# A change to a kernel

A Trainium2 kernel in Tile. Each change is traced through the code before it is run; then its result is given, and at the end why.

## The inputs

The reference program's inputs, by name, type and shape:

~~~text
x: float32 [128, 128, 2048]
itok_B_0_15: int32 [128]
itok_B_8_3872: int32 [128]
L0_cond_weights: float32 [16, 128, 128]
L1_cond_log_dt: float32 [128]
L1_cond_C: float32 [128, 64, 2]
L1_cond_log_A_real: float32 [128, 64]
L1_cond_A_imag: float32 [128, 64]
L1_cond_D: float32 [128]
~~~

## The kernel

This version passes the check below. Lines that stand in the diff are not repeated here, as marked.

~~~python
# ... lines 1 to 5 stand in the diff
from concourse.masks import make_identity
F32 = mybir.dt.float32
FR = mybir.dt.float32r
I32 = mybir.dt.int32
U8 = mybir.dt.uint8
AF = mybir.ActivationFunctionType
ALU = mybir.AluOpType
PSUM = bass.MemoryType.PSUM
DRAM = bass.MemoryType.DRAM
P = 128
NB = 128
T = 2048
SEGS = (4, 4)
# ... lines 19 to 27 stand in the diff
LOG2E = 1.4426950408889634
LN2_HI = 0.693359375
LN2_LO = -2.12194440e-4
def _inv2pi():
    v = 1.0 / (2.0 * math.pi)
    c1 = math.floor(v * 2**14) / 2**14
    c2 = math.floor((v - c1) * 2**26) / 2**26
    return c1, c2, v - c1 - c2
C1, C2, C3 = _inv2pi()
def _body(ctx, tc, x, cond, lens, w0, log_dt, cmat, log_ar, a_im, dvec, out):
    nc = tc.nc
    H = P
    const = ctx.enter_context(tc.tile_pool(name="const", bufs=1))
    dram = ctx.enter_context(tc.tile_pool(name="dram", bufs=1, space=DRAM))
    ps_y = ctx.enter_context(tc.tile_pool(name="ps_y", bufs=1, space=PSUM))
    ps_u = ctx.enter_context(tc.tile_pool(name="ps_u", bufs=2, space=PSUM))
    ps_a = ctx.enter_context(tc.tile_pool(name="ps_a", bufs=4, space=PSUM))
# ... lines 45 to 65 stand in the diff
        return pin(nc.sync.dma_start(*args))
    def mm(*args, **kw):
# ... lines 68 to 73 stand in the diff
            self.nch = 2 * SEGS[s]
            self.bs = P // self.nch
            self.ng = NB // self.bs
            self.banks = self.nch // 4
            self.xb = 8 // self.nch
            self.n = NB * self.banks
            self.at = 0
            self.fetched = 0
            self.xi, self.wb = {}, {}
            self.stage = None
        def fetch(self):
            s, b0 = self.s, self.fetched * self.xb
            if b0 >= NB:
                return
            assert self.fetched <= (self.at // self.banks) // self.xb + 2
            self.fetched += 1
            ts = self.nch * P
            xi = xin_pool.tile([P, self.xb, ts], F32, tag="xi", name=f"xi{s}_{b0}")
            dma(xi, x[b0 : b0 + self.xb, :, SEG0[s] : SEG0[s] + ts].rearrange("b c t -> c b t"))
# ... lines 93 to 102 stand in the diff
            g, bi = divmod(b, self.bs)
            if bi == 0 and half == 0:
                self.stage = self.pools[g % len(self.pools)].tile([P, H, self.nch, self.bs], F32, tag="stage", name=f"stage{self.s}_{g}")
            while self.fetched <= b // self.xb + ahead and self.fetched * self.xb < NB:
                self.fetch()
            ps = ps_a.tile([P, 4, P], F32, tag="aux", name=f"l0_{self.s}_{b}_{half}")
# ... lines 109 to 115 stand in the diff
    stores = []
    def store():
        if stores:
            s, g, stage, k = stores.pop(0)
            q = H // NPIECE
            hs = slice(k * q, (k + 1) * q)
            dma(
                xt_d[s][hs, :, g, :].rearrange("h t n -> t h n"),
                stage[:, hs].rearrange("p h c b -> p h (c b)"),
# ... lines 125 to 146 stand in the diff
        lnf = small("lnf", NB)
        v.tensor_copy(lnf, lni)
        ti = small("ti", T // P, I32)
        nc.gpsimd.iota(ti, [[P, T // P]], base=0, channel_multiplier=1)
        tf = small("tf", T // P)
        v.tensor_copy(tf, ti)
        for s in range(NSEG):
# ... lines 154 to 163 stand in the diff
        cc = small("cc", 2 * NST)
        nc.sync.dma_start(cc, cmat.rearrange("h n r -> h (n r)"))
        la = small("la")
        nc.sync.dma_start(la, log_ar)
        ai = small("ai")
        nc.sync.dma_start(ai, a_im)
        def exp_parts(xv, w, tag):
            n, r, u = (pool.tile([P, 16 * NST], F32, tag="b4", bufs=6, name=f"e{k}_{tag}")[:, :w] for k in range(3))
            v.tensor_scalar(r, xv, -87.0, 88.0, ALU.max, ALU.min)
            v.tensor_scalar(n, r, LOG2E, MAGIC, ALU.mult, ALU.add)
            v.tensor_scalar(n, n, -MAGIC, None, ALU.add)
            v.scalar_tensor_tensor(r, n, -LN2_HI, r, ALU.mult, ALU.add)
            v.scalar_tensor_tensor(r, n, -LN2_LO, r, ALU.mult, ALU.add)
            v.tensor_scalar(u, r, 1.0 / 5040, None, ALU.mult)
            for k in (720, 120, 24, 6, 2):
                v.scalar_tensor_tensor(u, u, 1.0 / k, r, ALU.add, ALU.mult)
            v.scalar_tensor_tensor(r, u, 1.0, r, ALU.add, ALU.mult)
            sc = pool.tile([P, 16 * NST], I32, tag="b4", bufs=6, name=f"i_{tag}")
            v.tensor_scalar(sc[:, :w], n, 127.0, 8388608.0, ALU.add, ALU.mult)
            return r, sc[:, :w].bitcast(F32)
        def rnd(dst, src, grid=1.0):
            v.tensor_scalar(dst, src, MAGIC * grid, None, ALU.add)
            v.tensor_scalar(dst, dst, -MAGIC * grid, None, ALU.add)
        dt = small("dt", 1)
        p_, s_ = exp_parts(ldt, 1, "dt")
        v.scalar_tensor_tensor(dt, p_, 1.0, s_, ALU.add, ALU.mult)
        ea = small("ea")
        p_, s_ = exp_parts(la, NST, "la")
        v.scalar_tensor_tensor(ea, p_, 1.0, s_, ALU.add, ALU.mult)
        re = small("re")
        v.tensor_scalar(re, ea, dt[:, 0:1], -1.0, ALU.mult, ALU.mult)
        th = small("th")
        v.tensor_scalar(th, ai, dt[:, 0:1], None, ALU.mult)
        yield
        th1r = small("th1", NST, FR)
        v.tensor_copy(th1r, th)
        th1 = th1r.bitcast(F32)
        th2 = small("th2")
        v.tensor_sub(th2, th, th1)
        a0 = small("a0")
        a1 = small("a1")
        a2 = small("a2")
        fhi = small("fhi")
        flo = small("flo")
        v.tensor_scalar(a0, th1, C1, None, ALU.mult)
        rnd(a1, a0)
        v.tensor_sub(a0, a0, a1)
        v.tensor_scalar(a1, th2, C1, None, ALU.mult)
        v.scalar_tensor_tensor(a1, th1, C2, a1, ALU.mult, ALU.add)
        v.tensor_scalar(a2, th2, C2, None, ALU.mult)
        v.scalar_tensor_tensor(a2, th, C3, a2, ALU.mult, ALU.add)
        v.tensor_add(fhi, a0, a1)
        rnd(fhi, fhi, 2.0**-12)
        v.tensor_sub(a0, a0, fhi)
        v.tensor_add(a0, a0, a1)
        v.tensor_add(flo, a0, a2)
        yield
        NP9 = 9 * NST
        ang = pool.tile([P, 2, NP9], F32, tag="ang", name="ang")
        g = ang[:, 0, :]
        q = ang[:, 1, :]
        for k in range(9):
            v.tensor_scalar(g[:, k * NST : (k + 1) * NST], fhi, float(2**k), None, ALU.mult)
        rnd(q, g)
        v.tensor_sub(g, g, q)
        for k in range(9):
            gk = g[:, k * NST : (k + 1) * NST]
            v.scalar_tensor_tensor(gk, flo, float(2**k), gk, ALU.mult, ALU.add)
        rnd(q, g)
        v.tensor_sub(g, g, q)
        v.tensor_scalar(q, g, 0.25, None, ALU.add)
        tmp = pool.tile([P, 16 * NST], F32, tag="b4", bufs=6, name="tmp9")[:, :NP9]
        rnd(tmp, q)
        v.tensor_sub(q, q, tmp)
        v.tensor_scalar(ang, ang, 2.0 * math.pi, None, ALU.mult)
        v.tensor_scalar(ang, ang, -3.1415925, 3.1415925, ALU.max, ALU.min)
        yield
        sh = small("sh")
        nc.scalar.activation(sh, g[:, :NST], AF.Sin, scale=0.5)
        nc.scalar.activation(ang, ang, AF.Sin)
        sn, cs = g, q
        rem = pool.tile([P, 16 * NST], F32, tag="b4", bufs=6, name="rem")[:, :NP9]
        for k in range(9):
            v.tensor_scalar(rem[:, k * NST : (k + 1) * NST], re, float(2**k), None, ALU.mult)
        p_, s_ = exp_parts(rem, NP9, "mag")
        er = small("er")
        v.tensor_scalar(a0, s_[:, :NST], -1.0, None, ALU.add)
        v.tensor_mul(a1, p_[:, :NST], s_[:, :NST])
        v.tensor_add(a0, a0, a1)
        v.tensor_mul(a0, a0, cs[:, :NST])
        v.tensor_mul(a1, sh, sh)
        v.scalar_tensor_tensor(er, a1, -2.0, a0, ALU.mult, ALU.add)
        v.scalar_tensor_tensor(rem, p_, 1.0, s_, ALU.add, ALU.mult)
        v.tensor_mul(sn, sn, rem)
        v.tensor_mul(cs, cs, rem)
        yield
        def pw(k):
            return cs[:, k * NST : (k + 1) * NST], sn[:, k * NST : (k + 1) * NST]
# ... lines 262 to 275 stand in the diff
        v.tensor_mul(csr, ni, ai)
        v.tensor_mul(a0, nr, ea)
        v.tensor_sub(csr, csr, a0)
        v.tensor_mul(csi, ni, ea)
        v.tensor_mul(a0, nr, ai)
        v.tensor_add(csi, csi, a0)
        v.tensor_scalar(csi, csi, -1.0, None, ALU.mult)
        v.reciprocal(a1, den)
        v.tensor_mul(csr, csr, a1)
        v.tensor_mul(csi, csi, a1)
        yield
        def cmul(o_r, o_i, x_r, x_i, y_r, y_i, t):
            v.tensor_mul(o_r, x_r, y_r)
            v.tensor_mul(t, x_i, y_i)
            v.tensor_sub(o_r, o_r, t)
            v.tensor_mul(o_i, x_r, y_i)
            v.tensor_mul(t, x_i, y_r)
            v.tensor_add(o_i, o_i, t)
# ... lines 294 to 306 stand in the diff
            v.tensor_copy(o_r[:, 1, :], b_r)
            v.tensor_copy(o_i[:, 1, :], b_i)
            for lev in range(1, 4):
                n = 2**lev
                b_r, b_i = (a[:, None, :].to_broadcast([P, n, NST]) for a in pw(k0 + lev))
                cmul(o_r[:, n : 2 * n, :], o_i[:, n : 2 * n, :], o_r[:, :n, :], o_i[:, :n, :],
                     b_r, b_i, ctmp[:, :n, :])
        powers(gr, gi, 0)
        yield
        powers(hr, hi, 4)
        yield
# ... lines 318 to 324 stand in the diff
                for k in range(4):
                    nc.tensor.transpose(pt[:, k, :], asm[:, k].rearrange("p n r -> p (n r)"), ident)
                nc.scalar.copy(tab[:, :, qd * 4 : qd * 4 + 4].rearrange("p h k -> p k h"), pt)
                yield tab
            if idx is not None:
                nc.sync.dma_start(
                    tab_d[:, :, idx, :].rearrange("g p n -> p g n"),
                    tab.rearrange("p (g h) k -> p g (h k)", h=HG),
                )
        def run_table(holder, *args):
            for tab in emit_table(*args):
                holder[0] = tab
                yield
        hold = [None]
        yield from run_table(hold, 4, ((hr, 2.0), (hi, -2.0)), "a1c")
        a1c = hold[0]
        cmul16((zr, zi), (gr, gi), (csr, csi))
        yield
        yield from run_table(hold, None, ((zr, 1.0), (zi, 1.0)), "cg")
        cg = hold[0]
        zt = pool.tile([P, 127], F32, tag="zt", name="zt")
        v.memset(zt, 0.0)
        nc.sync.dma_start(kp_d[:, 0:127], zt)
        d1 = pool.tile([1, H], F32, tag="d1", name="d1")
        nc.sync.dma_start(d1, dvec.rearrange("(o h) -> o h", o=1))
        v.tensor_scalar(d1, d1, 1.0, None, ALU.add)
        for q4 in range(4):
            kp = ps_u.tile([16, 32, 16], F32, tag="u", name=f"kp{q4}")
            hq = slice(q4 * 32, q4 * 32 + 32)
# ... lines 354 to 360 stand in the diff
            yield
        cmul16((zr, zi), (hr, hi), (cpr, cpi))
        yield
        yield from run_table(hold, 0, ((gr, 1.0), (gr, 1.0)), "gr")
        yield from run_table(hold, 1, ((gi, 1.0), (gi, 1.0)), "gi")
# ... lines 366 to 376 stand in the diff
        nc.scalar.copy(lr, pt[:, 0, :])
        nc.scalar.copy(li, pt[:, 1, :])
        yield
    stage_pool = ctx.enter_context(tc.tile_pool(name="stage", bufs=1))
    with ExitStack() as st:
        stage_pool0 = st.enter_context(tc.tile_pool(name="stage0", bufs=1))
        prep_pool = st.enter_context(tc.tile_pool(name="prep", bufs=1))
        tab_pool = st.enter_context(tc.tile_pool(name="tabp", bufs=2))
        gen = prep(prep_pool, tab_pool)
        next(gen)
        first = First(0, (stage_pool0, stage_pool))
        done = False
        for k in range(first.n):
            first.unit()
            store()
            if k % PACE == 0 and not done and next(gen, 0) == 0:
                done = True
        for _ in gen:
            pass
        for _ in range(2):
            store()
    with ExitStack() as st:
        xs_pool = st.enter_context(tc.tile_pool(name="xs", bufs=3))
        s_pool = st.enter_context(tc.tile_pool(name="st", bufs=2))
        xr_pool = st.enter_context(tc.tile_pool(name="xr", bufs=3))
        o_pool = st.enter_context(tc.tile_pool(name="o", bufs=2))
        w_pool = st.enter_context(tc.tile_pool(name="wts", bufs=2))
        g_pool = st.enter_context(tc.tile_pool(name="gen", bufs=1))
        units = [(s, h) for s in range(NSEG) for h in range(H)]
        U = {}
        def w_load(s, h0):
            if s == 0 and h0 % HG == 0:
# ... lines 409 to 470 stand in the diff
            xr = xr_pool.tile([P, nch, P], F32, tag="xr", name=f"xr{s}_{h}")
            dma(xr, xt_d[s][h])
            U[(*u, "xr")] = xr
        def carry_load(u):
            s, h = u
            sr = s_pool.tile([P, SEGS[s], NB], F32, tag="sr", bufs=3, name=f"sr{s}_{h}")
            if s > 0:
                dma(sr[:, 0, :], car_d[s - 1][h])
            U[(*u, "sr")] = sr
        def split(u):
            s, h = u
            m = SEGS[s]
            bs = P // (2 * m)
# ... lines 484 to 499 stand in the diff
            xp, xh, xl = U[(*u, "x")]
            pu = ps_u.tile([P, SEGS[u[0]], NB], F32, tag="u", name=f"u{u[0]}_{u[1]}")
            puf = pu.rearrange("p c b -> p (c b)")
            ops = [(w["bh"], xh), (w["bh"], xl), (w["bl"], xh)]
            k = 0
            for r in range(2):
                for a, b in ops:
                    mm(puf, a[:, r, :], b[:, r, :], start=k == 0, stop=k == 5, skip_group_check=True)
                    k += 1
            U[(*u, "u")] = pu
        def chain(u, k):
            s, h = u
# ... lines 512 to 528 stand in the diff
            if co is not None:
                dma(car_d[s][h], co)
        def ssplit(u):
            s, h = u
            m = SEGS[s]
            sr = U[(*u, "sr")]
# ... lines 535 to 542 stand in the diff
            xp, xh, xl = U[(*u, "x")]
            if part == 0:
                U[(*u, "y")] = tuple(
                    ps_y.tile([P, SEGS[u[0]], NB], F32, tag=f"y{r}", name=f"y{r}_{u[0]}_{u[1]}") for r in range(2)
                )
            dst, c, r, start = ((0, 0, 0, True), (1, 1, 0, True), (1, 0, 1, False))[part]
            d = U[(*u, "y")][dst].rearrange("p c b -> p (c b)")
            for k, (a, b) in enumerate(((w["th"], xh), (w["th"], xl), (w["tl"], xh))):
                mm(d, a[:, c * P : (c + 1) * P], b[:, r, :], start=start and k == 0, stop=False, skip_group_check=True)
        def cmm(u, par):
            w = U[(*u, "w")]
            sh, sl, k0 = U[(*u, "s")]
            d = U[(*u, "y")][par][:, k0:].rearrange("p c b -> p (c b)")
            for k, (a, b) in enumerate(((w["ch"], sh), (w["ch"], sl), (w["cl"], sh))):
                mm(d, a[:, par * P : (par + 1) * P], b[:, k0:].rearrange("p c b -> p (c b)"),
# ... lines 558 to 564 stand in the diff
            if part >= nch // 2:
                return
            xp = U[(*u, "x")][0]
            if part == 0:
                U[(*u, "o")] = o_pool.tile([P, nch, P], F32, tag="o", name=f"o{s}_{h}")
            if part % 2 == 0:
                U[(*u, "z")] = ps_a.tile([P, 4, P], F32, tag="aux", name=f"z{s}_{h}_{part}")
            o, z = U[(*u, "o")], U[(*u, "z")]
            for k in range(2):
# ... lines 574 to 580 stand in the diff
            dma(out[:, h, SEG0[s] : SEG0[s] + 2 * P * SEGS[s]], o.rearrange("p c t -> p (c t)"))
            for key in ("w", "x", "u", "sr", "s", "y", "o", "z"):
                U.pop((*u, key), None)
        n = len(units)
        def at(i, f, *args):
            if 0 <= i < n:
                f(units[i], *args)
        def pair(i, f):
# ... lines 589 to 608 stand in the diff
            s, h = u
            if h == 0 and s + 1 < NSEG:
                first = First(s + 1, (stage_pool,))
                period = (H - 8) // first.ng
            todo = 0
            if first is not None:
                g, ph = divmod(h, period)
                if g < first.ng:
                    nf = FILL[s]
                    np_ = period - nf
                    if ph < np_:
                        want = NPIECE - (NPIECE * (ph + 1)) // np_
                        while len(stores) > want:
                            store()
                        if ph == np_ - 1:
                            while first.fetched * first.xb < min(NB, first.at // first.banks + 3 * first.xb):
                                first.fetch()
                    else:
                        ph -= np_
                        todo = (32 * (ph + 1)) // nf - (32 * ph) // nf
                else:
                    store()
                    store()
            else:
                store()
                store()
            def l0(left):
                nonlocal todo
                want = (todo_all * left) // 7
                while todo > want:
                    first.unit()
# ... lines 640 to 681 stand in the diff
def kernel(**inputs):
    import numpy as np
    import concourse.bacc as bacc
    from concourse.bass_utils import run_bass_kernel_spmd
    nc = bacc.Bacc("TRN2", target_bir_lowering=False, num_devices=1)
    arrays, args = {}, []
    for name in _INS:
        a = np.ascontiguousarray(inputs[name])
        arrays[f"in_{name}"] = a
        args.append(nc.dram_tensor(f"in_{name}", a.shape, mybir.dt.from_np(a.dtype), kind="ExternalInput").ap())
    args.append(nc.dram_tensor("out_0", (NB, P, T), F32, kind="ExternalOutput").ap())
    with ExitStack() as es:
        tc = es.enter_context(tile.TileContext(nc))
        with ExitStack() as ctx:
            _body(ctx, tc, *args)
    r = run_bass_kernel_spmd(nc, [arrays], core_ids=[0])
    return r.results[0]["out_0"]
~~~

## The check

Each version is built for the chip and then run in the instruction-level simulator with its race detector on. The run must end, and the outputs must be finite and agree with the reference within bounds. A version can fail by a data race, a semaphore race, a deadlock, NaN or inf, wrong values, a read of memory that it has not written, or a refusal by the build. The simulator fills memory that was never written with NaN and refuses most reads of bytes that still belong to an earlier tile. Tile gives a tile its slot at its first write; tiles of one tag take their slots in the order in which the code first writes them, while other ready work may be reordered; a deadlock over slots is found when the kernel is built.

## Change 1, to the kernel above

~~~diff
--- before.py
+++ after.py
@@ -1,5 +1,5 @@
 import math
-from contextlib import ExitStack
+from contextlib import ExitStack, nullcontext
 import concourse.bass as bass
 import concourse.tile as tile
 from concourse import mybir
@@ -19,9 +19,13 @@
 NSEG = len(SEGS)
 HG = 8
 NPIECE = 16
+NREP = 32
 FILL = (4, 4)
 PRIO = 200
 PACE = 4
+GEN1 = 5
+PINS = "av"
+SWAP = [k ^ 1 for k in range(32)]
 NST = 64
 SEG0 = [2 * P * sum(SEGS[:k]) for k in range(NSEG)]
 MAGIC = 12582912.0
@@ -45,21 +49,21 @@
     xin_pool = ctx.enter_context(tc.tile_pool(name="xin", bufs=3))
     wb_pool = ctx.enter_context(tc.tile_pool(name="wb", bufs=4))
     xt_d = [dram.tile([H, P, n, P], F32, name=f"xt{s}") for s, n in enumerate(2 * m for m in SEGS)]
-    wp_d = dram.tile([16 * P, P], F32, name="wp_d")
     kp_d = dram.tile([H, 383], F32, name="kp_d")
-    rep_d = [dram.tile([P, HG, 383], F32, name=f"rep{g}") for g in range(H // HG)]
+    rep_d = [dram.tile([NREP, HG, 383], F32, name=f"rep{g}") for g in range(H // HG)]
     tab_d = dram.tile([H // HG, P, 6, HG * 16], F32, name="tab_d")
     car_d = [dram.tile([H, P, NB], F32, name=f"car{s}") for s in range(NSEG - 1)]
     ident = const.tile([P, P], F32, name="ident")
     make_identity(nc, ident)
-    rotm = const.tile([P, P], F32, name="rotm")
     lr = const.tile([P, H], F32, name="lr")
     li = const.tile([P, H], F32, name="li")
     mask = [const.tile([P, 2, m, NB], U8, name=f"mask{s}") for s, m in enumerate(SEGS)]
-    gidx = const.tile([P, NB], I32, name="gidx")
+    gidx = const.tile([1, NB], I32, name="gidx")
+    wsb = const.tile([P, 16, P], F32, name="wsb")
     def bcast(src, n):
         return bass.AP(tensor=src.tensor, offset=src.offset, ap=[[0, P], [1, n]])
     pinned = [False]
+    picks = []
     def pin(ins):
         return tc.keep_in_program_order(ins) if pinned[0] else ins
     def dma(*args):
@@ -68,6 +72,14 @@
         return pin(nc.tensor.matmul(*args, **kw))
     def tr(*args):
         return pin(nc.tensor.transpose(*args))
+    def acopy(*args):
+        return pina(nc.scalar.copy(*args))
+    def vec(op, *args):
+        return pinv(getattr(nc.vector, op)(*args))
+    def pina(ins):
+        return tc.keep_in_program_order(ins) if pinned[0] and "a" in PINS else ins
+    def pinv(ins):
+        return tc.keep_in_program_order(ins) if pinned[0] and "v" in PINS else ins
     class First:
         def __init__(self, s, pools):
             self.s, self.pools = s, pools
@@ -93,10 +105,11 @@
             for k in range(self.xb):
                 b = b0 + k
                 wb = wb_pool.tile([P, P], F32, tag="wb", name=f"wb{s}_{b}")
-                nc.gpsimd.indirect_dma_start(
-                    out=wb[:, :], out_offset=None, in_=wp_d[:, :],
-                    in_offset=bass.IndirectOffsetOnAxis(ap=gidx[:, b : b + 1], axis=0),
-                )
+                with tc.issue_after(picks[-4].ins) if len(picks) >= 4 else nullcontext():
+                    at = nc.gpsimd.value_load(gidx[0:1, b : b + 1], min_val=0, max_val=15 * P)
+                    picks.append(
+                        pin(nc.gpsimd.tensor_copy(wb, wsb.rearrange("p k d -> p (k d)")[:, bass.ds(at, P)]))
+                    )
                 self.xi[b], self.wb[b] = xi[:, k], wb
         def unit(self, ahead=2):
             b, half = divmod(self.at, self.banks)
@@ -109,7 +122,7 @@
             for k in range(4):
                 c = half * 4 + k
                 mm(ps[:, k, :], self.xi[b][:, c * P : (c + 1) * P], self.wb[b], start=True, stop=True)
-            nc.scalar.copy(self.stage[:, :, half * 4 : half * 4 + 4, bi].rearrange("p d c -> p c d"), ps)
+            acopy(self.stage[:, :, half * 4 : half * 4 + 4, bi].rearrange("p d c -> p c d"), ps)
             self.at += 1
             if bi == self.bs - 1 and half == self.banks - 1:
                 stores.extend((self.s, g, self.stage, k) for k in range(NPIECE))
@@ -125,22 +138,12 @@
             )
     def prep(pool, tabp):
         v = nc.vector
-        def small(name, w=NST, dt=F32):
-            return pool.tile([P, w], dt, tag=name, name=name)
-        ci = small("ci", NB, I32)
-        nc.sync.dma_start(ci, bcast(cond, NB))
-        cf = small("cf", NB)
-        v.tensor_copy(cf, ci)
-        pi = small("pi", 1, I32)
-        nc.gpsimd.iota(pi, [[0, 1]], base=0, channel_multiplier=1)
-        pf = small("pf", 1)
-        v.tensor_copy(pf, pi)
-        v.tensor_scalar(cf, cf, 128.0, pf[:, 0:1], ALU.mult, ALU.add)
-        v.tensor_copy(gidx, cf)
-        wt = tabp.tile([P, 16, P], F32, tag="tab", name="wt")
-        nc.sync.dma_start(wt, w0.rearrange("k c d -> c k d"))
-        v.tensor_tensor(wt, wt, ident[:, None, :].to_broadcast([P, 16, P]), ALU.add)
-        nc.sync.dma_start(wp_d.rearrange("(k c) d -> c k d", c=P), wt)
+        def small(name, w=NST, dt=F32, tag=None):
+            return pool.tile([P, w], dt, tag=tag or name, name=name)
+        nc.sync.dma_start(wsb, w0.rearrange("k c d -> c k d"))
+        v.tensor_tensor(wsb, wsb, ident[:, None, :].to_broadcast([P, 16, P]), ALU.add)
+        nc.sync.dma_start(gidx, cond.rearrange("(o b) -> o b", o=1))
+        v.tensor_scalar(gidx, gidx, P, None, ALU.mult)
         yield
         lni = small("ci2", NB, I32)
         nc.sync.dma_start(lni, bcast(lens, NB))
@@ -154,10 +157,6 @@
             for c in range(2 * SEGS[s]):
                 k = SEG0[s] // P + c
                 v.tensor_scalar(mask[s][:, c % 2, c // 2, :], lnf, tf[:, k : k + 1], None, ALU.is_gt)
-        idp = ident.rearrange("p (n r) -> p n r", r=2)
-        rop = rotm.rearrange("p (n r) -> p n r", r=2)
-        v.tensor_copy(rop[:, :, 1], idp[:, :, 0])
-        v.tensor_scalar(rop[:, :, 0], idp[:, :, 1], -1.0, None, ALU.mult)
         yield
         ldt = small("ldt", 1)
         nc.sync.dma_start(ldt, log_dt.rearrange("(h o) -> h o", o=1))
@@ -262,14 +261,17 @@
         ccv = cc.rearrange("p (n r) -> p n r", r=2)
         c0, c1 = ccv[:, :, 0], ccv[:, :, 1]
         ei = pw(0)[1]
-        nr, ni, csr, csi, cpr, cpi = (small(n) for n in ("nr", "ni", "csr", "csi", "cpr", "cpi"))
+        nr, ni, csr, csi, cpr = (
+            small(n, tag=t) for n, t in (("nr", "th"), ("ni", "th2"), ("csr", "flo"), ("csi", "la"), ("cpr", "re"))
+        )
+        cpi = small("cpi")
         v.tensor_mul(nr, c0, er)
         v.tensor_mul(a0, c1, ei)
         v.tensor_sub(nr, nr, a0)
         v.tensor_mul(ni, c0, ei)
         v.tensor_mul(a0, c1, er)
         v.tensor_add(ni, ni, a0)
-        den = small("den")
+        den = small("den", tag="fhi")
         v.tensor_mul(den, ea, ea)
         v.tensor_mul(a0, ai, ai)
         v.tensor_add(den, den, a0)
@@ -294,13 +296,16 @@
         l1r, l1i = pw(0)
         cmul(cpr, cpi, csr, csi, l1r, l1i, a0)
         gr, gi, hr, hi, zr, zi = (pool.tile([P, 16, NST], F32, tag="b4", bufs=6, name=f"pw{k}") for k in range(6))
-        ctmp = pool.tile([P, 8, NST], F32, tag="ctmp", name="ctmp")
+        def scratch():
+            return pool.tile([P, 8, NST], F32, tag="t2", name="ctmp")
         def cmul16(o, x, y):
             y = [a[:, None, :].to_broadcast([P, 8, NST]) for a in y]
+            ctmp = scratch()
             for k in range(2):
                 c = slice(8 * k, 8 * k + 8)
                 cmul(o[0][:, c], o[1][:, c], x[0][:, c], x[1][:, c], *y, ctmp)
         def powers(o_r, o_i, k0):
+            ctmp = scratch()
             v.memset(o_r[:, 0, :], 1.0)
             v.memset(o_i[:, 0, :], 0.0)
             b_r, b_i = pw(k0)
@@ -318,7 +323,7 @@
         def emit_table(idx, rows, name):
             tab = tabp.tile([P, H, 16], F32, tag="tab", name=f"tab_{name}")
             for qd in range(4):
-                asm = pool.tile([P, 4, NST, 2], F32, tag="asm", name=f"asm_{name}_{qd}")
+                asm = pool.tile([P, 4, NST, 2], F32, tag="t2", name=f"asm_{name}_{qd}")
                 for r, (src, f) in enumerate(rows):
                     v.tensor_scalar(asm[:, :, :, r], src[:, qd * 4 : qd * 4 + 4, :], f, None, ALU.mult)
                 pt = ps_y.tile([P, 4, H], F32, tag=f"y{qd % 2}", name=f"pt_{name}_{qd}")
@@ -354,7 +359,7 @@
             for k in range(32):
                 h = q4 * 32 + k
                 nc.tensor.matmul(kp[:, k, :], a1c[:, h, :], cg[:, h, :], start=True, stop=True)
-            ksb = pool.tile([16, 32, 16], F32, tag="ksb", name=f"ksb{q4}")
+            ksb = pool.tile([16, 32, 16], F32, tag="t2", name=f"ksb{q4}")
             nc.scalar.copy(ksb, kp)
             v.tensor_add(ksb[0:1, :, 0], ksb[0:1, :, 0], d1[:, hq])
             nc.sync.dma_start(kp_d[hq, 127:383].rearrange("h (i j) -> i h j", j=16), ksb)
@@ -366,11 +371,11 @@
         yield from run_table(hold, 2, ((zr, 1.0), (zi, 1.0)), "a1b")
         yield from run_table(hold, 3, ((zi, -1.0), (zr, 1.0)), "a2b")
         yield from run_table(hold, 5, ((hi, -2.0), (hr, -2.0)), "a2c")
-        asm = pool.tile([P, 4, NST, 2], F32, tag="asm", name="asm_l")
+        asm = pool.tile([P, 4, NST, 2], F32, tag="t2", name="asm_l")
         b_r, b_i = pw(8)
         for r in range(2):
             v.tensor_copy(asm[:, 0, :, r], b_r)
-            v.tensor_copy(asm[:, 1, :, r], b_i)
+            v.tensor_scalar(asm[:, 1, :, r], b_i, 2.0 * r - 1.0, None, ALU.mult)
         pt = ps_y.tile([P, 4, H], F32, tag="y0", name="pt_l")
         for k in range(2):
             nc.tensor.transpose(pt[:, k, :], asm[:, k].rearrange("p n r -> p (n r)"), ident)
@@ -409,62 +414,71 @@
                 dma(
                     rep_d[h0 // HG],
                     bass.AP(tensor=kp_d[0:1, 0:1].tensor, offset=kp_d[h0 : h0 + 1, 0:1].offset,
-                            ap=[[0, P], [383, HG], [1, 383]]),
+                            ap=[[0, NREP], [383, HG], [1, 383]]),
                 )
             if h0 % HG == 0:
                 tabs = w_pool.tile([P, 6, HG, 16], F32, tag="tabs", name=f"tabs{s}_{h0}")
                 dma(tabs.rearrange("p a h k -> p a (h k)"), tab_d[h0 // HG])
                 U["tabs"] = tabs
             traw = g_pool.tile([P, 2, 256], F32, tag="traw", bufs=2, name=f"traw{s}_{h0}")
-            r0 = rep_d[h0 // HG][0:1, h0 % HG : h0 % HG + 1, 127:128]
-            dma(
-                traw,
-                bass.AP(tensor=r0.tensor, offset=r0.offset, ap=[[HG * 383 - 1, P], [383, 2], [1, 256]]),
-            )
+            for q in range(0, P, NREP):
+                r0 = rep_d[h0 // HG][0:1, h0 % HG : h0 % HG + 1, 127 - q : 128 - q]
+                dma(
+                    traw[q : q + NREP],
+                    bass.AP(tensor=r0.tensor, offset=r0.offset, ap=[[HG * 383 - 1, NREP], [383, 2], [1, 256]]),
+                )
             U[(s, h0, "l")] = (U["tabs"], traw)
         def w_gen(s, h0):
             tabs, traw = U[(s, h0, "l")]
             k0 = h0 % HG
             tmp = g_pool.tile([P, 2, 16, 16], F32, tag="gtmp", name=f"gtmp{s}_{h0}")
-            def outer(a1, a2, rev, name):
+            d3 = [P, 16, 16]
+            made = []
+            for a1, a2, rev, name in ((2, 3, True, "bt"), (4, 5, False, "cr")):
                 o = g_pool.tile([P, 2, 16, 16], F32, tag=name, name=f"{name}{s}_{h0}")
-                d3 = [P, 16, 16]
+                made.append(o)
+                if name == "cr":
+                    U[(s, h0, "g")] = (traw, *made)
                 for k in range(2):
                     x1, x2, g1, g2 = (tabs[:, i, k0 + k, :] for i in (a1, a2, 0, 1))
                     if rev:
                         x1, x2, g1, g2 = (a[:, ::-1] for a in (x1, x2, g1, g2))
                     i1, i2 = (a[:, :, None].to_broadcast(d3) for a in (x1, x2))
                     j1, j2 = (a[:, None, :].to_broadcast(d3) for a in (g1, g2))
-                    nc.gpsimd.tensor_tensor(o[:, k], i1, j1, ALU.mult)
-                    nc.gpsimd.tensor_tensor(tmp[:, k], i2, j2, ALU.mult)
-                nc.gpsimd.tensor_tensor(o, o, tmp, ALU.add)
-                return o
-            U[(s, h0, "g")] = (traw, outer(2, 3, True, "bt"), outer(4, 5, False, "cr"))
-        def w_split(s, h0):
-            traw, bt, cr = U.pop((s, h0, "g"))
-            U.pop((s, h0, "l"))
+                    yield pin(nc.gpsimd.tensor_tensor(o[:, k], i1, j1, ALU.mult))
+                    yield pin(nc.gpsimd.tensor_tensor(tmp[:, k], i2, j2, ALU.mult))
+                yield pin(nc.gpsimd.tensor_tensor(o, o, tmp, ALU.add))
+        gens = []
+        def gen_some(k):
+            while gens and k > 0:
+                if next(gens[0], None) is None:
+                    gens.pop(0)
+                else:
+                    k -= 1
+        def w_parts(s, h0, name, shape, src):
+            hi = w_pool.tile(shape, FR, tag=name + "h", name=f"{name}h{s}_{h0}")
+            acopy(hi, src)
+            lo = w_pool.tile(shape, FR, tag=name + "l", name=f"{name}l{s}_{h0}")
+            for k in range(2):
+                w = U.setdefault((s, h0 + k, "w"), {})
+                w[name + "h"], w[name + "l"] = hi[:, k], lo[:, k]
+            return lambda: vec("tensor_sub", lo, src, hi.bitcast(F32))
+        def w_split_b(s, h0):
+            bt = U[(s, h0, "g")][1]
             pb = ps_a.tile([P, 2, 2, P], F32, tag="aux", name=f"pb{s}_{h0}")
             for k in range(2):
                 for half in range(2):
                     tr(pb[:, k, half, :], bt[:, k, half * 8 : half * 8 + 8, :].rearrange("p i j -> p (i j)"), ident)
-            def parts(src, shape, name):
-                hi = w_pool.tile(shape, FR, tag=name + "h", name=f"{name}h{s}_{h0}")
-                lo = w_pool.tile(shape, FR, tag=name + "l", name=f"{name}l{s}_{h0}")
-                nc.scalar.copy(hi, src)
-                nc.vector.tensor_sub(lo, src, hi.bitcast(F32))
-                return hi, lo
-            bh, bl = parts(pb, [P, 2, 2, P], "b")
-            th, tl = parts(traw, [P, 2, 256], "t")
-            ch, cl = parts(cr.rearrange("p h i j -> p h (i j)"), [P, 2, 256], "c")
-            rr = w_pool.tile([P, 2, P], F32, tag="rr", name=f"rr{s}_{h0}")
-            for k in range(2):
-                h = h0 + k
-                nc.vector.tensor_scalar(rr[:, k], ident, lr[:, h : h + 1], None, ALU.mult)
-                nc.vector.scalar_tensor_tensor(rr[:, k], rotm, li[:, h : h + 1], rr[:, k], ALU.mult, ALU.add)
-            for k in range(2):
-                U[(s, h0 + k, "w")] = dict(
-                    th=th[:, k], tl=tl[:, k], bh=bh[:, k], bl=bl[:, k], ch=ch[:, k], cl=cl[:, k], r=rr[:, k]
-                )
+            los.append(w_parts(s, h0, "b", [P, 2, 2, P], pb))
+        def w_split_tc(s, h0):
+            traw, bt, cr = U.pop((s, h0, "g"))
+            U.pop((s, h0, "l"))
+            los.append(w_parts(s, h0, "t", [P, 2, 256], traw))
+            los.append(w_parts(s, h0, "c", [P, 2, 256], cr.rearrange("p h i j -> p h (i j)")))
+        los = []
+        def w_split_lo():
+            while los:
+                los.pop(0)()
         def load(u):
             s, h = u
             nch = 2 * SEGS[s]
@@ -484,16 +498,20 @@
             xr = U.pop((*u, "xr")).rearrange("p g (c r b) -> p g c r b", r=2, b=bs)
             xp = xs_pool.tile([P, 2, m, NB], F32, tag="xp", bufs=4, name=f"xp{s}_{h}")
             for r in range(2):
-                nc.vector.tensor_copy(
+                acopy(
                     xp[:, r].rearrange("p c (g b) -> p c g b", b=bs),
                     xr[:, :, :, r, :].rearrange("p g c b -> p c g b"),
                 )
             xh = xs_pool.tile([P, 2, m * NB], FR, tag="xh", name=f"xh{s}_{h}")
-            xl = xs_pool.tile([P, 2, m * NB], FR, tag="xl", name=f"xl{s}_{h}")
             for r in range(2):
-                f = xp[:, r].rearrange("p c b -> p (c b)")
-                nc.scalar.copy(xh[:, r], f)
-                nc.vector.tensor_sub(xl[:, r], f, xh[:, r].bitcast(F32))
+                acopy(xh[:, r], xp[:, r].rearrange("p c b -> p (c b)"))
+            U[(*u, "x")] = (xp, xh)
+        def split_lo(u):
+            s, h = u
+            xp, xh = U[(*u, "x")]
+            xl = xs_pool.tile([P, 2, SEGS[s] * NB], FR, tag="xl", name=f"xl{s}_{h}")
+            for r in range(2):
+                vec("tensor_sub", xl[:, r], xp[:, r].rearrange("p c b -> p (c b)"), xh[:, r].bitcast(F32))
             U[(*u, "x")] = (xp, xh, xl)
         def bmm(u):
             w = U[(*u, "w")]
@@ -512,17 +530,18 @@
             last = k == SEGS[s] - 1
             if k >= SEGS[s] or (last and s == NSEG - 1):
                 return
-            pu, sr, w = U[(*u, "u")], U[(*u, "sr")], U[(*u, "w")]
-            if s > 0 or k > 0:
-                mm(pu[:, k, :], w["r"], sr[:, k, :], start=False, stop=True, skip_group_check=True)
+            pu, sr = U[(*u, "u")], U[(*u, "sr")]
+            dst = sr[:, k + 1, :] if not last else s_pool.tile([P, NB], F32, tag="co", bufs=3, name=f"co{s}_{h}")
+            with tc.high_priority(offset=PRIO):
+                if s == 0 and k == 0:
+                    acopy(dst, pu[:, k, :])
+                else:
+                    sw = s_pool.tile([P, NB], F32, tag="sw", name=f"sw{s}_{h}_{k}")
+                    vec("stream_shuffle", sw, sr[:, k, :], SWAP)
+                    vec("scalar_tensor_tensor", dst, sr[:, k, :], lr[:, h : h + 1], pu[:, k, :], ALU.mult, ALU.add)
+                    vec("scalar_tensor_tensor", dst, sw, li[:, h : h + 1], dst, ALU.mult, ALU.add)
             if last:
-                co = s_pool.tile([P, NB], F32, tag="co", name=f"co{s}_{h}")
-                with tc.high_priority(offset=PRIO):
-                    nc.scalar.copy(co, pu[:, k, :])
-                U[(*u, "co")] = co
-            else:
-                with tc.high_priority(offset=PRIO):
-                    nc.scalar.copy(sr[:, k + 1, :], pu[:, k, :])
+                U[(*u, "co")] = dst
         def carry_store(u):
             s, h = u
             co = U.pop((*u, "co"), None)
@@ -535,8 +554,8 @@
             k0 = 1 if s == 0 else 0
             sh = s_pool.tile([P, m, NB], FR, tag="sh", name=f"sh{s}_{h}")
             sl = s_pool.tile([P, m, NB], FR, tag="sl", name=f"sl{s}_{h}")
-            nc.scalar.copy(sh[:, k0:], sr[:, k0:])
-            nc.vector.tensor_sub(sl[:, k0:], sr[:, k0:], sh[:, k0:].bitcast(F32))
+            acopy(sh[:, k0:], sr[:, k0:])
+            pin(nc.gpsimd.tensor_sub(sl[:, k0:], sr[:, k0:], sh[:, k0:].bitcast(F32)))
             U[(*u, "s")] = (sh, sl, k0)
         def tmm(u, part):
             w = U[(*u, "w")]
@@ -558,7 +577,7 @@
                    start=False, stop=k == 2, skip_group_check=True)
         def merge(u, par):
             xp = U[(*u, "x")][0]
-            nc.vector.copy_predicated(xp[:, par], mask[u[0]][:, par], U[(*u, "y")][par])
+            vec("copy_predicated", xp[:, par], mask[u[0]][:, par], U[(*u, "y")][par])
         def outz(u, part):
             s, h = u
             nch = 2 * SEGS[s]
@@ -574,7 +593,7 @@
                 c = 2 * part + k
                 tr(z[:, c % 4, :], xp[:, c % 2, c // 2, :], ident)
             if part % 2 == 1:
-                nc.scalar.copy(o[:, part * 2 - 2 : part * 2 + 2, :], z)
+                acopy(o[:, part * 2 - 2 : part * 2 + 2, :], z)
         def out_store(u):
             s, h = u
             o = U[(*u, "o")]
@@ -589,20 +608,25 @@
             if 0 <= i < n and units[i][1] % 2 == 0:
                 f(*units[i])
         pinned[0] = True
-        for i in (0, 2, 4):
+        for i in (0, 2):
             pair(i, w_load)
-        pair(0, w_gen)
+        gens.append(w_gen(0, 0))
+        gen_some(99)
         for i in range(4):
             at(i, load)
         for i in range(2):
             at(i, carry_load)
             at(i, split)
-        pair(0, w_split)
-        pair(2, w_gen)
+            at(i, split_lo)
+        pair(0, w_split_b)
+        pair(0, w_split_tc)
+        w_split_lo()
+        pair(4, w_load)
+        gens.append(w_gen(0, 2))
+        gen_some(99)
         at(0, bmm)
         for k in range(4):
             at(0, chain, k)
-        at(0, carry_store)
         at(0, ssplit)
         first = None
         for i, u in enumerate(units):
@@ -640,42 +664,48 @@
                     todo -= 1
             todo_all = todo
             at(i + 4, load)
+            at(i - 1, carry_store)
+            at(i - 2, out_store)
             at(i + 2, carry_load)
+            at(i - 1, merge, 0)
+            at(i - 1, merge, 1)
             at(i + 2, split)
             at(i + 1, bmm)
-            at(i + 1, chain, 0)
+            for k in range(4):
+                at(i + 1, chain, k)
+            at(i + 2, split_lo)
             l0(6)
             at(i, tmm, 0)
             at(i - 1, outz, 0)
             l0(5)
-            pair(i + 2, w_split)
-            pair(i + 6, w_load)
-            pair(i + 4, w_gen)
+            pair(i + 2, w_split_b)
+            pair(i + 4, lambda *u: gens.append(w_gen(*u)))
+            gen_some(GEN1)
             at(i, tmm, 1)
-            at(i + 1, chain, 1)
             at(i - 1, outz, 1)
             l0(4)
             at(i, tmm, 2)
+            at(i + 1, ssplit)
             at(i - 1, outz, 2)
+            pair(i + 2, w_split_tc)
+            w_split_lo()
+            pair(i + 6, w_load)
             l0(3)
             at(i, cmm, 0)
-            at(i, merge, 0)
-            at(i + 1, chain, 2)
             at(i - 1, outz, 3)
             l0(2)
             at(i, cmm, 1)
-            at(i, merge, 1)
-            at(i + 1, chain, 3)
-            at(i + 1, ssplit)
+            gen_some(5 - GEN1)
             l0(1)
-            at(i + 1, carry_store)
-            at(i - 1, out_store)
             l0(0)
             if h == H - 1 and first is not None:
                 assert first.at == first.n
                 first = None
+        at(n - 1, merge, 0)
+        at(n - 1, merge, 1)
         for part in range(4):
             at(n - 1, outz, part)
+        at(n - 2, out_store)
         at(n - 1, out_store)
 _INS = ["x", "itok_B_0_15", "itok_B_8_3872", "L0_cond_weights", "L1_cond_log_dt", "L1_cond_C",
         "L1_cond_log_A_real", "L1_cond_A_imag", "L1_cond_D"]
~~~

### Trace

1. The diff in order.
   - Constants NREP, GEN1, PINS and SWAP arrive.
   - `wp_d` goes, `rep_d` shrinks to 32 rows, `rotm` goes, `gidx` becomes [1,128], and `wsb` [P,16,P] is new in `const`.
   - Helpers pin ACT and DVE work. `fetch` replaces the indirect DMA with `value_load` plus a GpSimd copy.
   - `prep` builds `wsb` and `gidx`, reuses the tags th, th2, flo, la, re and fhi, and merges ctmp, asm and ksb into "t2". The sign of `li` alternates.
   - `w_load` issues four traw DMAs. `w_gen` becomes a generator. The split of weights is cut into b, tc and lo parts.
   - `split` moves to ACT with a separate `split_lo`. `chain` uses a shuffle and two DVE operations. `sl` moves to GpSimd.
   - The loop moves merge, carry_store, out_store, chain and ssplit.

2. Weight pick. The old gather took row `128*cond + c` of w0+I. Now `wsb[c,k,d]` has `ident` added, and column `128*cond` of the flat view, width 128, is the same matrix. cond=15 gives 1920..2047, inside 2048. `gidx` is written by DMA and then scaled by `P`, and the largest value 1920 is exact in fp32. All of it precedes the first yield, so `next(gen)` emits it before `First(0)`. `value_load` of pick k+4 is held behind pick k, so few registers are live. GpSimd touches only SBUF here.

3. wb slots. With nch=8, xb=1 and `ahead=2`, block b fetches b+2, so three wb tiles live in four slots, and the three xi slots free through matmuls emitted earlier. No waiting cycle appears.

4. Rotation. Old `out[2n] = lr*s[2n] - li*s[2n+1]` and `out[2n+1] = lr*s[2n+1] + li*s[2n]`. The new `li` carries `2.0*r-1.0`: -b_i on even partitions, +b_i on odd. SWAP sends partition p to p^1 within each 32. `dst = lr*s + u`, then `+ li*sw`: even gives -b_i*s[2n+1], odd +b_i*s[2n]. Identical. The first operation has one PSUM input, `pu`, within the limit the Trainium skill's PSUM page gives for VectorE, and all SBUF inputs start at partition 0.

5. Does the chain read unwritten sr? For s=0, k=0 writes sr[:,1] from pu[:,0], k=1 reads it, k=3 writes co. ssplit uses k0=1. For s=1, sr[:,0] comes from the carry DMA. Everything read is written.

6. Toeplitz load. For q=96, p=31 the start column is 127-96-31=0; for q=0, p=0 the end column is 127+255=382 of 383. Step `HG*383-1` moves one replica row and one column back, so partition q+p reads column 127-(q+p) as before. The last start, row 31, stays inside 32 rows. The four DMAs fill all 128 partitions of traw.

7. Tag reuse in prep, one slot each. th and th2 are last read in the a1/a2 lines, flo and fhi in the g loop, la in `exp_parts(la...)`, re in the rem loop. nr, ni, csr, csi, cpr and den are written only later. In "t2", each ctmp is used up inside its call, each asm ends at its transposes before the next is written, and ksb ends at its store. All three are 2048 bytes. No old tile is read after its successor's write.

8. Space in the prep phase, bytes per partition.
   - const: 3*512 + 2048 + 8192 + 512 = 12288.
   - xin 12288, wb 2048, two stages 131072, tab 16384, b4 24576, t2 2048, ang 4608, zt and d1 1024: with const, 206336.
   - Smalls: fifteen of 256 = 3840, three of 512 = 1536, ti, tf, ldt and dt at most 256: 5632. Total 211968.
   
   The Trainium skill's SBUF page leaves 224-16 KiB, about 208 KiB, so it fits by about 900.

9. Space in the main phase. const+xin+wb+stage 92160; xs 40960; st: sr 6144, sh and sl 8192, co 1536, sw 1024 = 16896; xr 12288; o 8192; wts 6144+24576 = 30720; gen 4096+6144 = 10240. Sum 211456, also under about 212,800. PSUM stays at 2+2+4 banks.

10. Does the generator keep up? A w_gen yields 10 operations, five for bt and five for cr. Unit 0 appends pair 4 and emits bt, unit 1 emits cr and sets "g", unit 2 calls `w_split_b` on pair 4. On resuming, the finished one returns None and is popped without using count. bt(i+4) is written after the transposes of bt(i+2), cr(i+4) in unit i+1 after `w_split_tc(i+2)` and its lo subtraction. If `keep_in_program_order` returned None, gen_some would drop generators early and `.ins` would fail; its body is left out, and the code passes its result on with `return`.

11. Slots in the loop.
    - traw: pair i+6 loads after tc(i+2), two slots suffice; the prelude loads pair 4 after pair 0 is split.
    - xp at unit i: i-1 to i+2, four slots; outz(i-2) ended in unit i-1.
    - xh and xl: i, i+1, i+2 in three.
    - y: merge(i-1) is emitted before tmm(i,0), so its single bank set is free.
    - o: store(i-2) and store(i-3) precede outz(i-1,0), two slots.
    - co: i and i+1 after carry_store(i-1), three slots.
    - sh and sl: i+1 takes i-1's slot, whose cmm has been emitted.

12. Can pb hold up aux? Its DVE read is deferred to `w_split_lo`. With todo 8, l0(4) allocates one aux tile and outz part 2 another: pb plus two, and z of part 0 is freed by an earlier ACT copy. Four slots cover it. Pinned ACT, DVE and PE streams all follow emission order, and each wait points to earlier emitted work.

13. Results and order. merge(i-1) follows cmm(i-1,1) and precedes outz(i-1); the last unit gets merges, outz and both stores after the loop. carry_store of s=0, h runs at unit h+1, carry_load of s=1, h at unit 126+h: later for every h. In the prelude load(3) waits for xr(0), which split(0) frees on ACT without any later DMA.

14. Weighing. No fault follows from the printed lines. The riskiest new access is the register-addressed read of `wsb`, closed by the write of `wsb` and `gidx` before the first yield and by the range 0..1920. Remaining doubt lies in the margin of about 900 bytes, the rank of `cond`, and what the pin helper returns. The forecast is that the version passes.

Verdict before the run: it passes the check (chance of passing: 80 in 100).

### Result

The version passed the check.

## Why change 1 passed

A near version deadlocked:

~~~text
DeadlockException: Deadlock detected!
Tile traw0_4_4188 (needed by I-4189, InstDMACopy from kernel.py::70) is waiting for a slot of tag 'traw' of pool 'gen' (bufs=2); all of that tag's slots are held by traw0_0_4178, traw0_2_4183.
Tile wb1_4_5409 (needed by I-5419, InstTensorCopy from kernel.py::111) is waiting for a slot of tag 'wb' of pool 'wb' (bufs=4); all of that tag's slots are held by wb1_0_5176, wb1_1_5189, wb1_2_5202, wb1_3_5368.
Tile cr0_2_4258 (needed by I-4259, InstTensorTensor from kernel.py::448) is waiting for a slot of tag 'cr' of pool 'gen' (bufs=1); all of that tag's slots are held by cr0_0_4200.
[cut]
~~~

From that version to this one (the hunks that bear on the fault; 4 others are left out):

~~~diff
--- before.py
+++ after.py
@@ -601,5 +609,5 @@
                 f(*units[i])
         pinned[0] = True
-        for i in (0, 2, 4):
+        for i in (0, 2):
             pair(i, w_load)
         gens.append(w_gen(0, 0))
@@ -610,5 +618,9 @@
             at(i, carry_load)
             at(i, split)
-        pair(0, w_split)
+            at(i, split_lo)
+        pair(0, w_split_b)
+        pair(0, w_split_tc)
+        w_split_lo()
+        pair(4, w_load)
         gens.append(w_gen(0, 2))
         gen_some(99)
~~~

The prelude could most easily have broken. `traw` has two slots. Pair 0's slot is freed only by its `acopy` and the `tensor_sub` held in `los`. The `acopy` is pinned behind the copies of `split` for units 0 and 1, which need `xr` from `load`, the `tensor_sub` reads what that `acopy` writes, and the DMAs are pinned as well.

The near version ran `for i in (0, 2, 4)`, so the DMA of `traw0_4` was emitted before those loads. The message has `traw0_4` waiting on `traw0_0` and `traw0_2`. The cycle is: `traw0_4` waits for pair 0's split, that split for the `split` copies, those copies for `xr`, and `xr` for its place behind `traw0_4`. `cr0_2` waiting on `cr0_0` fits the same stuck split; the `wb1_4` line is likely a consequence. The message does not print the engine-order edges, which come from the code.

This version loads pairs 0 and 2 first and puts `pair(4, w_load)` after `w_split_lo()`, so the third `traw` waits only on work that needs no later DMA.

The kernel before change 1 also had `for i in (0, 2, 4)`. Its `nc.scalar.copy` and `tensor_sub` were unpinned, so pair 0's readers could run ahead of `split`.

The deciding rule, from the code: where every instruction on a queue from there on is pinned, one that waits for a slot holds back every later one on that queue.

The trace in hindsight. The forecast was right. Step 11 decided it with "the prelude loads pair 4 after pair 0 is split", and step 13 added that `split(0)` frees `xr` "without any later DMA". Step 14 instead named the `wsb` read as the riskiest access.

The recounts hold: 211968 and 211456 bytes against about 212,800, ten yields per `w_gen`, eight `l0` units at most per unit.

Step 10 rested on the left-out body of `keep_in_program_order`, step 2 on a guess about live registers, and step 14 doubted the rank of `cond`, which the list of inputs prints. The pass settles all three for the build and the simulator, and that the pools fit for the build. Nothing was run on a chip.

To carry over. When a change pins compute engines to program order beside an already pinned DMA queue, recount each tag in the prelude: a load beyond `bufs` must be emitted after every load that the reads which free its slot, and the work pinned ahead of those reads, still wait for.
